# A change to a kernel

A Trainium2 kernel in raw Bass. Each change is traced through the code before it is run; then its result is given, and at the end why.

## The inputs

From the reference program:

~~~python
kernel_name = 'mk_seq_postln_d1_jaxref_r4_981e43'
~~~

The reference program's inputs, by name, type and shape:

~~~text
L0_attn_x: float32 [32, 512, 256]
L0_attn_W_attn: float32 [256, 512]
L0_attn_b_attn: float32 [512]
L0_attn_W_k2: float32 [256, 256]
L0_attn_b_k2: float32 [256]
L0_attn_W_proj: float32 [256, 256]
L0_attn_b_proj: float32 [256]
L0_ffn_router_indices: int32 [512, 2]
L0_ffn_routing_weights: float32 [512, 8]
L0_ffn_gate_up_proj: float32 [8, 256, 512]
L0_ffn_gate_up_proj_bias: float32 [8, 512]
L0_ffn_down_proj: float32 [8, 256, 256]
L0_ffn_down_proj_bias: float32 [8, 256]
~~~

## The kernel

This version passes the check below. Parts that the changes do not touch are left out, as marked.

~~~python
from contextlib import ExitStack
import numpy as np
import concourse.bass as bass
from concourse import mybir
F32 = mybir.dt.float32
F32R = mybir.dt.float32r
BF16 = mybir.dt.bfloat16
I32 = mybir.dt.int32
ALU = mybir.AluOpType
ACT = mybir.ActivationFunctionType
P = 128
HEADS, HEAD_DIM = 16, 16
GROUP = 4
GROUPS = HEADS // GROUP
UNITS = 2 * GROUPS
SLOTS = 10
LEAD = 5
HIGH, LOW = 0, 1
PARTS_Q = (HIGH, HIGH, LOW)
PARTS_K = (HIGH, LOW, HIGH)
TERMS = len(PARTS_Q)
SCORE_ROWS = TERMS * HEAD_DIM
MAX_PARTS = 2
SIDES, SIDE = 2, 64
MASKED = -1e30
LN_EPS = 1e-5
HUGE = 3e38
SWIGLU_ALPHA, LIMIT = 1.702, 7.0
KEY_BANKS = [[(h, 0, 0)] for h in range(4)] + [[(h, 3, 0), (h, 1, 128)] for h in range(4)] + [
    [(0, 2, 0), (2, 2, 256)], [(1, 2, 0), (3, 2, 256)]]
BANK_OF = {(h, kb): (n, col) for n, parts in enumerate(KEY_BANKS) for h, kb, col in parts}
MAX_BANKS = [[(h, 3, 0)] for h in (1, 0, 3, 2)] + [[(h, 2, 0), (h, 0, 384)] for h in (1, 0, 3, 2)] + [
    [(1, 1, 0), (3, 1, 256)], [(0, 1, 0), (2, 1, 256)]]
MAX_BEFORE = [sum(len(b) for b in MAX_BANKS[:n]) for n in range(SLOTS + 1)]
TRIANGLES = [(512, 2, 1), (512, 2, 1), (512, 2, 2), (512, 2, 2), (256, 4, 1)]
PIECES = {(7, 4): ("k", 0, 0), (0, 4): ("q", 0, 1), (1, 4): ("k", 1, 2), (2, 4): ("q", 1, 3),
          (4, 4): ("k2", 0, 4), (5, 4): ("k2", 1, 5)}
N_PIECES = len(PIECES)
RING, KEY_DEPTH, MAX_DEPTH, JUNK = 6, 3, 3, 2
RUNS = {0: (0, 1, 2), 3: (3, 4), 5: (5, 6, 7), 8: (8, 9)}
FFN_SLOTS = (3, 4, 5, 7, 8, 9)
USUAL = {"proj": ((3, 4), (6, 4)), "added": ((3, 5), (6, 5)), "stats": ((4, 5), (5, 5), (7, 5), (8, 1)),
         "var": ((8, 3),), "guess": ((8, 4),), "refine": ((8, 5),), "apply": ((8, 8), (11, 5), (12, 4), (13, 2)), "store": ((13, 4),)}
LAST = {"proj": ((3, 4), (4, 4)), "added": ((3, 6), (4, 6)), "stats": ((3, 8), (3, 9), (4, 8), (4, 9)),
        "var": ((5, 0),), "guess": ((5, 1),), "refine": ((5, 2),), "apply": ((5, 3), (5, 4), (5, 5), (5, 6)), "store": ((5, 7),)}
def piece_ending(place, slot, ahead, batches):
    if (place, slot) not in PIECES:
        return None
    kind, hf, turn = PIECES[place, slot]
    b = ahead + (2 if place == UNITS - 1 else 1)
    return (kind, hf, b, N_PIECES * b + turn) if 0 <= b < batches else None
def build_layer(nc, x, x_turned, w_attn, b_qk, w_k2, w_proj, b_proj,
                router_indices, routing_weights, w_up, b_up, w_down, b_down, out):
    batches, tokens, width = x.shape
    blocks = tokens // P
    halves = width // P
    pairs = HEADS // SIDES
    pairs_half = pairs // halves
    experts, _, inter2 = w_up.shape
    inter = inter2 // 2
    routed = router_indices.shape[0]
    assert (tokens, width) == (512, 256) and routed == tokens and inter == width and batches > 1
    end = UNITS * batches
    n_rows = experts * inter2 // P
    last = blocks - 1
    ctx = ExitStack()
    with ctx:
        def sb(name, shape, dt=F32):
            return ctx.enter_context(nc.sbuf_tensor(name, shape, dt))
        def ps(name, cols):
            return ctx.enter_context(nc.psum_tensor(name, [P, cols], F32))
        def sem(name):
            return ctx.enter_context(nc.semaphore(name))
        ident = sb("ident", [P, P])
        wq = [sb(f"wq_{part}", [P, halves, 2 * halves, P], F32R) for part in "hl"]
        wk2 = [sb(f"wk2_{part}", [P, halves, halves, P], F32R) for part in "hl"]
        wp = sb("wp", [P, halves, width])
        bias_qk = sb("bias_qk", [P, 3 * halves])
        bias2 = sb("bias2", [P, width])
        stacks_at = nc.sbuf_base
        stack_q = [sb(f"stack_q{i}", [P, pairs, tokens], F32R) for i in range(2)]
        stack_k = [sb(f"stack_k{i}", [P, pairs, tokens], F32R) for i in range(2)]
        stack_k2 = [sb(f"stack_k2{i}", [P, pairs, tokens], F32R) for i in range(2)]
        prob_at = nc.sbuf_base
        prob = [sb(f"prob{i}", [P, 1024]) for i in range(RING)]
        wq_full = nc.alloc_sbuf_tensor_at("wq_full", [P, halves, 2 * halves, P], F32, offset=prob_at)
        wk2_full = nc.alloc_sbuf_tensor_at("wk2_full", [P, halves, halves, P], F32, offset=prob_at + pairs * tokens)
        row_ones = [nc.alloc_sbuf_tensor_at(f"row_ones{a}", [P, 3], F32, offset=prob_at + 2 * pairs * tokens + 32 * a) for a in range(2)]
        value1 = sb("value1", [P, blocks, HEADS, HEAD_DIM + 1])
        value2 = sb("value2", [P, blocks, HEADS, HEAD_DIM + 1])
        x_in = [sb(f"x_in{i}", [P, blocks, width]) for i in range(3)]
        x_next = sb("x_next", [P, blocks, width])
        y_sum = [sb(f"y_sum{i}", [P, blocks, width]) for i in range(2)]
        y_second = [sb(f"y_second{i}", [P, blocks, GROUP, HEAD_DIM]) for i in range(2)]
        y_t = sb("y_t", [P, halves, tokens])
        x_full_at = nc.sbuf_base
        x_full = sb("x_full", [P, halves, tokens])
        x_t = [sb(f"x_t_{part}", [P, halves, tokens], F32R) for part in "hl"]
        heads_t = sb("heads_t", [P, tokens])
        part_f = [sb(f"part_f{i}", [P, tokens]) for i in range(2)]
        part_h = [sb(f"part_h{i}", [P, tokens], F32R) for i in range(2)]
        part_l = [sb(f"part_l{i}", [P, tokens], F32R) for i in range(2)]
        max_cols = [sb(f"max_cols{i}", [P, 2, SIDES, pairs, blocks]) for i in range(2)]
        neg_h = sb("neg_h", [64, P], F32R)
        neg_l = sb("neg_l", [64, P], F32R)
        mask_rows = [sb(f"mask_rows{i}", [P, tokens], BF16) for i in range(2)]
        mask_first = sb("mask_first", [P, P], BF16)
        junk = [sb(f"junk{i}", [P, tokens], BF16) for i in range(JUNK)]
        sum_floor = sb("sum_floor", [P, 1])
        rden = sb("rden", [P, blocks, GROUP])
        stats = sb("stats", [P, blocks, 6])
        mean_var = sb("mean_var", [P, blocks, 2])
        var_eps = sb("var_eps", [P, blocks])
        log_var = sb("log_var", [P, blocks])
        rstd = sb("rstd", [P, 5, blocks])
        shift = sb("shift", [P, blocks])
        x1_routed = nc.alloc_sbuf_tensor_at("x1_routed", [P, blocks, width], F32, offset=x_full_at)
        score_t = [ps(f"score_t{i}", 512) for i in range(KEY_DEPTH)]
        score = [ps(f"score{i}", 512) for i in range(MAX_DEPTH)]
        out_t = ps("out_t", 512)
# ... lines 121 to 126 left out
        s_filled = [sem(f"s_filled{i}") for i in range(4)]
        s_key, s_qry, s_pv, s_turned, s_piece, s_yt_pe, s_proj, s_neg_pe = (
            sem(f"s_{n}") for n in ("key", "qry", "pv", "turned", "piece", "yt_pe", "proj", "neg_pe"))
        s_exp, s_heads, s_full, s_yt, s_negh, s_rstd, s_apply = (
            sem(f"s_{n}") for n in ("exp", "heads", "full", "yt", "negh", "rstd", "apply"))
        s_max, s_negl, s_value1, s_floor, s_rden, s_normal, s_attended, s_stats, s_aggr = (
            sem(f"s_{n}") for n in ("max", "negl", "value1", "floor", "rden", "normal", "attended", "stats", "aggr"))
        s_mask, s_split, s_xsplit, s_value2, s_added, s_biased, s_ln = (
            sem(f"s_{n}") for n in ("mask", "split", "xsplit", "value2", "added", "biased", "ln"))
        s_fin, s_fbias = sem("s_fin"), sem("s_fbias")
        s_fup = [sem(f"s_fup{i}") for i in range(2)]
# ... lines 138 to 145 left out
        GATE, UP, DOWN = range(3)
        def over_stack(name, stack, first, shape, dt=F32):
            at = stacks_at + (2 * stack + spare) * pairs * tokens * 4 + 4 * first
            return nc.alloc_sbuf_tensor_at(name, [P, *shape], dt, offset=at)[:, :] if len(shape) == 1 else \
                nc.alloc_sbuf_tensor_at(name, [P, *shape], dt, offset=at)[:, :, :]
# ... lines 151 to 173 left out
        EXPERTS_FROM, PER_EXPERT = 10, 6
        n_steps = EXPERTS_FROM + PER_EXPERT * (experts + 1)
        step_times = [SLOTS * u + s for u in range(ffn_first, end) for s in FFN_SLOTS]
        step_times += [SLOTS * u + s for u in range(end, end + UNITS) for s in range(0, SLOTS, 2)]
        step_at = {t: i for i, t in enumerate(step_times[:n_steps])}
        tail = 0
        while SLOTS * end + tail <= max(max(step_at) + 4, SLOTS * (end + UNITS + 1)):
            tail += SLOTS
        def up_of(time):
            i = step_at.get(time, 0) - EXPERTS_FROM
            ex, k = divmod(i, PER_EXPERT)
            if i < 0 or ex >= experts or k not in (0, 1, 2, 4):
                return None
            k = (0, 1, 2, None, 3)[k]
            return ex, k // 2, k % 2
        def down_of(time):
            i = step_at.get(time, 0) - EXPERTS_FROM
            ex, k = divmod(i, PER_EXPERT)
            return (ex - 1, (k - 3) // 2) if i >= PER_EXPERT and k in (3, 5) else None
        times = range(SLOTS * (-UNITS - 2), SLOTS * end + tail)
        NORMS = batches + 1
        TWICE_SCALE, TWICE_EPS = 1.0 + LN_EPS, LN_EPS * LN_EPS
        def due(what, time):
            for b in range(max(0, time // SLOTS // UNITS - 2), min(batches, time // SLOTS // UNITS)):
                for n, (u, slot) in enumerate((LAST if b == batches - 1 else USUAL)[what]):
                    if time == SLOTS * (UNITS * (b + 1) + u) + slot:
                        return b, n
            return None
        def unit_parts(unit):
            return unit // UNITS, unit % UNITS // GROUPS, unit % GROUPS
        def refine(e, m):
            e.wait_ge(s_rstd, 2 * (m + 1))
            e.tensor_tensor(rstd[:, 1, :], rstd[:, 0, :], rstd[:, 0, :], ALU.mult).then_inc(s_ln, 1)
# ... lines 207 to 218 left out
        def guess_rstd(e, m):
            e.wait_ge(s_ln, 7 * m + 1)
            e.activation(log_var[:, :], var_eps[:, :], ACT.Ln).then_inc(s_rstd, 1)
            e.wait_ge(s_rstd, 2 * m + 1)
            e.activation(rstd[:, 0, :], log_var[:, :], ACT.Exp, scale=-0.5).then_inc(s_rstd, 1)
        def apply_norm(e, m, t, dst, src):
            if t == 0:
                e.wait_ge(s_ln, 7 * (m + 1))
            e.activation(dst[:, t, :], src[:, t, :], ACT.Identity, bias=shift[:, t:t + 1],
                         scale=rstd[:, 4, t:t + 1]).then_inc(s_apply, 1)
        def fill_stack(e, a, i):
            stack = (stack_k, stack_k2)[a][i]
            zeros = bass.AP(ident[:, :].tensor, ident[:, :].offset, [list(ident[:, :].ap[0]), [0, pairs], [0, tokens]])
            e.activation(stack[:, :, :], zeros, ACT.Identity, bias=row_ones[a][:, 2:3], scale=0.0).then_inc(s_filled[2 * a + i], 1)
        def stack_piece(e, kind, hf, b, n):
# ... lines 234 to 237 left out
            if b >= 2:
                reader = UNITS * (b - 2) + (0 if kind == "k" else GROUPS) + (hf + 1) * GROUPS // halves - 1
                e.wait_ge(s_key, SLOTS * (reader + 1))
            for part, tile in enumerate((part_h[n % 2], part_l[n % 2])):
# ... lines 242 to 248 left out
        def take_stats(e, m, t, src):
            if t == 0 and m:
                e.wait_ge(s_aggr, m)
            e.bn_stats(stats[:, t, :], src[:, t, :]).then_inc(s_stats, 1)
        def aggregate(e, m):
            e.wait_ge(s_stats, blocks * (m + 1))
            if m:
                e.wait_ge(s_ln, 7 * m)
            for t in range(blocks):
                done = e.bn_aggr(mean_var[:, t, :], stats[:, t, :])
            done.then_inc(s_aggr, 1)
        block = ctx.enter_context(nc.Block())
        @block.sync
        def _(e):
# ... lines 263 to 266 left out
            for time in times:
# ... lines 268 to 270 left out
                if (place, slot) == (7, 5) and 0 <= b < batches:
                    if b == 0:
                        e.wait_ge(s_const, 3)
                    else:
                        e.wait_ge(s_value2, GROUPS * b)
                    e.dma_start(x_next[:, 0:last, :], x[b, 1:1 + last * P, :].rearrange("(t p) c -> p t c", p=P)).then_inc(s_next, 16)
                    e.dma_start(x_next[0:P - 1, last, :], x[b, 1 + last * P:tokens, :]).then_inc(s_next, 16)
# ... lines 278 to 296 left out
                for a, b in ((0, ahead + 1), (1, ahead)):
                    if (place, slot) == ((7, 3), (3, 3))[a] and 0 <= b < batches:
# ... lines 299 to 301 left out
                        for part, tile in enumerate((neg_h, neg_l)):
                            for side in range(SIDES):
                                row = SIDE * side + SCORE_ROWS + MAX_PARTS * a + part
                                e.dma_start(stack_q[b % 2][row:row + 1, :, :].bitcast(F32),
                                            tile[32 * side:32 * (side + 1), :].bitcast(F32)).then_inc(s_maxrow[a], 16)
                now_due = due("store", time)
                if now_due:
                    b = now_due[0]
# ... lines 310 to 340 left out
                e.dma_start(out[0].rearrange("(t p) c -> p t c", p=P)[:, rows2, :], result[:, rows2, :]).then_inc(s_out, 16)
            e.wait_ge(s_out, 16 * (batches + 2))
        @block.gpsimd
        def _(e):
            e.memset(ident[:, :], 1.0).then_inc(s_const, 1)
            e.wait_ge(s_const, 1)
            e.affine_select(out=ident[:, :], in_=ident[:, :], compare_op=ALU.is_equal, fill=0.0,
                            base=0, pattern=[[1, P]], channel_multiplier=-1).then_inc(s_const, 1)
            e.memset(x_next[:, :, :], 0.0).then_inc(s_const, 1)
            e.memset(value1[:, :, :, :], 1.0).then_inc(s_const, 1)
            e.memset(value2[:, :, :, :], 1.0).then_inc(s_const, 1)
            for tile in (mask_rows[0], mask_rows[1], mask_first):
                e.memset(tile[:, :], 0.0).then_inc(s_const, 1)
            e.wait_ge(s_const, 8)
            for a in range(2):
                tri = mask_rows[a][:, tokens - P:tokens]
                e.affine_select(out=tri, in_=tri, compare_op=ALU.is_ge, fill=MASKED, base=-a, pattern=[[-1, P]],
                                channel_multiplier=1).then_inc(s_const, 1)
            e.affine_select(out=mask_first[:, :], in_=mask_first[:, :], compare_op=ALU.is_ge, fill=MASKED, base=-1,
                            pattern=[[-1, P]], channel_multiplier=1).then_inc(s_const, 1)
            for time in times:
                unit, slot = divmod(time, SLOTS)
                place, ahead = unit % UNITS, unit // UNITS
                if 0 <= unit < end and slot % 2:
                    pair = time // 2
                    step, runs, cut = TRIANGLES[slot // 2]
                    view = prob[pair % RING][:, :].rearrange("p (r s) -> p r s", s=step)[:, :, 0:cut * P]
                    e.wait_ge(s_exp, time + 1)
                    e.affine_select(out=view, in_=view, compare_op=ALU.is_ge, fill=0.0, base=-unit_parts(unit)[1],
                                    pattern=[[0, runs], [0, cut], [1, P]], channel_multiplier=-1).then_inc(s_mask, 1)
                for half in range(2):
                    if (place, slot) == ((4, 4), (7, 6))[half] and 0 <= ahead < batches:
                        rows2 = x_in[ahead % 3][:, 2 * half:2 * half + 2, :]
                        wide = bass.AP(bias2[:, :].tensor, bias2[:, :].offset, [list(bias2[:, :].ap[0]), [0, 2], [1, width]])
                        e.wait_ge(s_value1, ahead + 1)
                        if ahead == 0:
                            e.wait_ge(s_bias, 1)
                        e.tensor_tensor(rows2, rows2, wide, ALU.add).then_inc(s_biased, 1)
                for a, b in ((0, ahead + 1), (1, ahead)):
                    if (place, slot) == ((7, 2), (3, 2))[a] and 0 <= b < batches:
                        e.wait_ge(s_negh, 2 * b + a + 1)
                        e.tensor_tensor(neg_l[:, :], neg_l[:, :].bitcast(F32), neg_h[:, :].bitcast(F32), ALU.subtract).then_inc(s_negl, 1)
                ended = time - 6
                piece = piece_ending(ended // SLOTS % UNITS, ended % SLOTS, ended // SLOTS // UNITS, batches)
                if piece:
                    n, i = piece[3], piece[3] % 2
                    e.wait_ge(s_full, n + 1)
                    if n >= 2:
                        was, was_hf = [v[:2] for v in PIECES.values() if v[2] == (n - 2) % N_PIECES][0]
                        e.wait_ge(s_stack[was, was_hf], 16 * TERMS * SIDES * ((n - 2) // N_PIECES + 1))
                    e.tensor_copy(part_h[i][:, :], part_f[i][:, :]).then_inc(s_split, 1)
                    e.wait_ge(s_split, 2 * n + 1)
                    e.tensor_tensor(part_l[i][:, :], part_f[i][:, :], part_h[i][:, :].bitcast(F32), ALU.subtract).then_inc(s_split, 1)
                for c in range(halves):
                    b = ahead + 2
                    if (place, slot) == (6, (4, 7)[c]) and 0 <= b < batches:
                        if c == 0:
                            e.wait_ge(s_xt, 16 * (b + 1))
                            if b:
                                e.wait_ge(s_piece, N_PIECES * b)
                        e.tensor_copy(x_t[HIGH][:, c, :], x_full[:, c, :]).then_inc(s_xsplit, 1)
                        e.wait_ge(s_xsplit, 2 * (halves * b + c) + 1)
                        e.tensor_tensor(x_t[LOW][:, c, :], x_full[:, c, :], x_t[HIGH][:, c, :].bitcast(F32),
                                        ALU.subtract).then_inc(s_xsplit, 1)
                if (place, slot) == (7, 4) and 0 <= ahead + 1 < batches:
                    b = ahead + 1
                    if b == 0:
                        e.wait_ge(s_wproj, 32)
                        e.tensor_tensor(bias2[:, :], bias2[:, :], bias2[:, :], ALU.add).then_inc(s_bias, 1)
                    e.wait_ge(s_x, 16 * (b + 1))
                    if b:
                        e.wait_ge(s_pv, GROUP * (UNITS * (b - 1) + GROUPS))
                    e.tensor_copy(value1[:, :, :, 0:HEAD_DIM],
                                  x_in[b % 3][:, :, :].rearrange("p t (h d) -> p t h d", d=HEAD_DIM)).then_inc(s_value1, 1)
                done = unit - 2
                if slot == 2 and 0 <= done < end:
                    b, a, g = unit_parts(done)
                    chans = slice(g * GROUP * HEAD_DIM, (g + 1) * GROUP * HEAD_DIM)
                    y = y_sum[b % 2][:, :, chans].rearrange("p t (h d) -> p t h d", d=HEAD_DIM)
                    e.wait_ge(s_normal, done + 1)
                    if a:
                        if g == 0:
                            e.wait_ge(s_value2, GROUPS * (b + 1))
                        e.tensor_tensor(y, y, y_second[g % 2][:, :, :, :], ALU.add).then_inc(s_added, 1)
                    else:
                        nxt = x_next[:, :, chans].rearrange("p t (h d) -> p t h d", d=HEAD_DIM)
                        if g == 0:
                            e.wait_ge(s_next, 32 * (b + 1))
                        if b >= 1:
                            e.wait_ge(s_pv, GROUP * (UNITS * (b - 1) + GROUPS + g + 1))
                        e.tensor_tensor(value2[:, :, GROUP * g:GROUP * g + GROUP, 0:HEAD_DIM], nxt, y,
                                        ALU.subtract).then_inc(s_value2, 1)
                now_due = due("var", time)
                if now_due:
                    b = now_due[0]
                    e.wait_ge(s_aggr, b + 1)
                    e.tensor_scalar(var_eps[:, :], mean_var[:, :, 1], TWICE_SCALE if b else 1.0, TWICE_EPS if b else LN_EPS,
                                    ALU.mult, ALU.add).then_inc(s_ln, 1)
                now_due = due("refine", time)
                if now_due:
                    refine(e, now_due[0])
                made = up_of(time - 2)
                if made and made[2] == 1:
                    n = halves * made[0] + made[1]
                    e.wait_ge(s_finv, 2 * (n + 1))
                    e.tensor_tensor(sigm[n % 2], gate[n % 2], sigm[n % 2], ALU.mult).then_inc(s_fglu, 1)
            e.wait_ge(s_aggr, NORMS)
            e.tensor_scalar(var_eps[:, :], mean_var[:, :, 1], LN_EPS, None, ALU.add).then_inc(s_ln, 1)
            refine(e, NORMS - 1)
        @block.scalar
        def _(e):
            e.preload_act_table_set("natural_log_exp_and_others")
            e.wait_ge(s_ones, 4)
            fill_stack(e, 0, 0)
            fill_stack(e, 1, 0)
            for time in times:
                unit, slot = divmod(time, SLOTS)
                place, ahead = unit % UNITS, unit // UNITS
                if 0 <= unit < end:
                    pair = time // 2
                    if slot % 2 == 0 and pair >= RING:
                        u, k = divmod(pair - RING, SLOTS // 2)
                        e.wait_ge(s_pv, GROUP * u + (1, 1, 3, 3, 4)[k])
                    e.wait_ge(s_key, time + 1)
                    e.activation(prob[pair % RING][:, slot % 2 * 512:slot % 2 * 512 + 512], score_t[time % KEY_DEPTH][:, :], ACT.Exp,
                                 scale=1.0 / np.sqrt(HEAD_DIM).item()).then_inc(s_exp, 1)
                piece = piece_ending(place, slot, ahead, batches)
                if piece:
                    kind, hf, b, n = piece
                    column = {"q": hf, "k": halves + hf, "k2": 2 * halves + hf}[kind]
                    e.wait_ge(s_piece, n + 1)
                    if n == 0:
                        e.wait_ge(s_wq, 32)
                    if n >= 2:
                        e.wait_ge(s_split, 2 * (n - 1))
                    e.activation(part_f[n % 2][:, :], misc[:, :], ACT.Identity, bias=bias_qk[:, column:column + 1]).then_inc(s_full, 1)
                ended = time - 9
                piece = piece_ending(ended // SLOTS % UNITS, ended % SLOTS, ended // SLOTS // UNITS, batches)
                if piece and piece[0] == "q" and piece[2] == 0:
                    stack_piece(e, *piece)
                    fill_stack(e, piece[1], 1)
                for a, b in ((0, ahead + 1), (1, ahead)):
                    if (place, slot) == ((7, 2), (3, 2))[a] and 0 <= b < batches:
                        m = 2 * b + a
                        e.wait_ge(s_neg_pe, m + 1)
                        if m:
                            e.wait_ge(s_maxrow[1 - a], 16 * MAX_PARTS * SIDES * (b + a))
                        e.activation(neg_h[:, :], misc[0:64, 0:P], ACT.Copy, scale=-1.0)
                        e.activation(neg_l[:, :].bitcast(F32), misc[0:64, 0:P], ACT.Copy, scale=-1.0).then_inc(s_negh, 1)
                if slot == 2 and 0 <= unit - 1 < end:
                    e.wait_ge(s_pv, GROUP * unit)
                    if unit == 1:
                        e.wait_ge(s_floor, GROUP)
                    if unit >= 2:
                        e.wait_ge(s_turned, unit - 1)
                    e.activation(heads_t[:, :], out_t[:, :], ACT.Identity, bias=sum_floor[:, 0:1]).then_inc(s_heads, 1)
                for hf in range(halves):
# ... lines 498 to 503 left out
                b = ahead - 1
                now_due = due("guess", time)
                if now_due:
                    guess_rstd(e, now_due[0])
                now_due = due("apply", time)
                if now_due:
                    b, t = now_due
# ... lines 511 to 546 left out
        def _(e):
            e.wait_ge(s_const, 11)
            e.wait_ge(s_empty, 1)
            def weigh(unit, kb, first, count, start=False, stop=False):
                b, a, g = unit_parts(unit)
                value = value2 if a else value1
                for h in range(GROUP):
                    n, col = BANK_OF[h, kb]
                    pair = (SLOTS * unit + n) // 2
                    at = n % 2 * 512 + col + first - P * kb
                    if h == 0 or BANK_OF[h, kb][0] // 2 != BANK_OF[h - 1, kb][0] // 2:
                        e.wait_ge(s_mask, pair + 1)
                    done = e.matmul(out_t[32 * h:32 * h + HEAD_DIM + 1, first:first + count], value[:, kb, GROUP * g + h, :],
                                    prob[pair % RING][:, at:at + count], start=start, stop=stop, skip_group_check=True)
                done.then_inc(s_pv, 1)
            for time in times:
                unit, slot = divmod(time, SLOTS)
                place, ahead = unit % UNITS, unit // UNITS
                for at in RUNS.get(slot, ()):
                    now = SLOTS * unit + at
                    here, later = 0 <= unit < end, 0 <= unit + LEAD < end
                    if here:
                        b, a, g = unit_parts(unit)
                        if at == 0 and g == 0:
                            if b < 2:
# ... lines 572 to 575 left out
                    if later:
                        b, a, g = unit_parts(unit + LEAD)
                        number = now + SLOTS * LEAD
                        if at == 0 and g % (GROUPS // halves) == 0:
                            hf = g * halves // GROUPS
                            e.wait_ge(s_stack["q", hf], 16 * TERMS * SIDES * (b + 1))
                            e.wait_ge(s_stack["k2" if a else "k", hf], 16 * TERMS * SIDES * (b + 1))
# ... lines 583 to 585 left out
                    for i in range(2):
                        if here and i < len(KEY_BANKS[at]):
                            b, a, g = unit_parts(unit)
                            h, kb, col = KEY_BANKS[at][i]
                            pair, side = divmod(GROUP * g + h, SIDES)
# ... lines 591 to 597 left out
                        if later and i < len(MAX_BANKS[at]):
                            b, a, g = unit_parts(unit + LEAD)
                            h, qb, col = MAX_BANKS[at][i]
                            pair, side = divmod(GROUP * g + h, SIDES)
# ... lines 602 to 606 left out
                            if i == len(MAX_BANKS[at]) - 1:
                                done.then_inc(s_qry, 1)
                if slot == 2 and 0 <= unit - 1 < end:
                    weigh(unit - 1, 1, P, 3 * P)
                    weigh(unit - 1, 3, 3 * P, P)
                    weigh(unit - 1, 2, 2 * P, 2 * P, stop=True)
                for a, b in ((0, ahead + 1), (1, ahead)):
                    if (place, slot) == ((7, 2), (3, 2))[a] and 0 <= b < batches:
                        e.wait_ge(s_max, MAX_BEFORE[SLOTS] * (UNITS * b + GROUPS * (a + 1)))
                        if unit < 2:
                            e.wait_ge(s_full, min(N_PIECES * (b + 1) + (4 if a else 0), N_PIECES * batches))
                        if unit >= 2:
                            e.wait_ge(s_normal, unit - 1)
                        e.transpose(misc[0:64, 0:P], max_cols[b % 2][:, a, :, :, :].rearrange("p s h q -> p (s h q)"),
                                    ident[:, :]).then_inc(s_neg_pe, 1)
                piece = piece_ending(place, slot, ahead, batches)
                if piece:
# ... lines 624 to 630 left out
                    if unit >= 2:
                        e.wait_ge(s_normal, unit - 1)
                    if place == UNITS - 1 and ahead + 1 >= 0:
                        e.wait_ge(s_negh, 2 * ahead + 3)
# ... lines 635 to 643 left out
                if 0 <= b < batches:
                    for hf in range(halves):
                        if (place, slot) == ((1, 4), (2, 4))[hf]:
                            e.wait_ge(s_heads, min(unit, end))
                            e.wait_ge(s_added, GROUPS * b + GROUPS // halves * (hf + 1))
                            if hf:
                                e.wait_ge(s_yt, halves * b + 1)
                            for t in range(blocks):
                                done = e.transpose(out_t[:, t * P:(t + 1) * P], y_sum[b % 2][:, t, hf * P:(hf + 1) * P], ident[:, :])
                            done.then_inc(s_yt_pe, 1)
                now_due = due("proj", time)
                if now_due:
                    b, pair = now_due
                    if b == 0 and pair == 0:
                        e.wait_ge(s_wproj, 32)
                    e.wait_ge(s_yt, halves * (b + 1))
                    e.wait_ge(s_heads, min(unit, end))
                    if pair:
                        e.wait_ge(s_attended, 2 * b + 1)
# ... lines 663 to 667 left out
                    done.then_inc(s_proj, 1)
                if slot == 7 and 0 <= unit - 1 < end:
                    e.wait_ge(s_heads, unit)
                    made = piece_ending(place, 4, ahead, batches)
# ... lines 672 to 675 left out
                    elif unit >= 2:
                        e.wait_ge(s_normal, unit - 1)
                    for t in range(blocks):
                        done = e.transpose(misc[:, t * P:(t + 1) * P], heads_t[:, t * P:(t + 1) * P], ident[:, :])
                    done.then_inc(s_turned, 1)
                if slot == 9 and 0 <= unit < end:
                    b, a, g = unit_parts(unit)
                    if a:
                        e.wait_ge(s_value2, GROUPS * b + g + 1)
                    elif g == 0:
                        e.wait_ge(s_value1, b + 1)
# ... lines 687 to 694 left out
                for hf, at in ((0, X1_0), (1, X1_1)):
                    if i == at:
                        if hf == 0:
                            e.wait_ge(s_x1, 16)
                            e.wait_ge(s_max, MAX_BEFORE[SLOTS] * end)
                        for t in range(blocks):
                            done = e.transpose(banks[hf][:, t * P:(t + 1) * P], x1_routed[:, t, hf * P:(hf + 1) * P], ident[:, :])
# ... lines 702 to 722 left out
                        done.then_inc(s_fturn, 1)
                made = up_of(time)
                if made:
                    ex, fb, two = made
                    n = halves * ex + fb
                    if (fb, two) == (0, 0):
                        e.wait_ge(s_fup[ex % 2], 16 * (ex // 2 + 1))
                    if n == 0:
                        if two:
                            e.wait_ge(s_fadd, 1)
                    else:
                        e.wait_ge(s_flift if two else s_fgate, 2 * n if two else n)
                    for c in range(halves):
                        done = e.matmul(banks[two], up_w[ex % 2][:, c, 2 * P * fb + two:2 * P * (fb + 1):2], x1_t[:, c, :],
                                        start=(c == 0), stop=(c == halves - 1))
                    done.then_inc(s_fgu, 1)
                made = down_of(time)
                if made:
                    ex, pair = made
                    if pair == 0:
                        e.wait_ge(s_finner, halves * (ex + 1))
                        e.wait_ge(s_fdown[ex % 2], 16 * (ex // 2 + 1))
                        if ex == 0:
                            e.wait_ge(s_fadd, 2)
                    if (ex, pair) != (0, 0):
                        e.wait_ge(s_facc, 2 * (2 * ex + pair))
                    for j in range(2):
                        t = 2 * pair + j
                        for c in range(halves):
                            done = e.matmul(banks[DOWN][:, j * width:(j + 1) * width], inner[ex % 2][:, c, t * P:(t + 1) * P],
                                            down_w[ex % 2][:, c, :], start=(c == 0), stop=(c == halves - 1))
                    done.then_inc(s_fdn, 1)
        @block.vector
        def _(e):
            e.wait_ge(s_const, 2)
            for a in range(2):
                first = SCORE_ROWS + MAX_PARTS * a
                e.tensor_tensor(row_ones[a][:, 0:2], ident[:, first:first + 2], ident[:, SIDE + first:SIDE + first + 2],
                                ALU.add).then_inc(s_ones, 1)
                e.wait_ge(s_ones, 2 * a + 1)
                e.tensor_tensor(row_ones[a][:, 2:3], row_ones[a][:, 0:1], row_ones[a][:, 1:2], ALU.add).then_inc(s_ones, 1)
            e.memset(out_t[:, :], 0.0).then_inc(s_empty, 1)
            for i, (parts, full) in enumerate(((wq, wq_full), (wk2, wk2_full))):
                if i == 0:
                    e.wait_ge(s_wq, 32)
                else:
                    e.wait_ge(s_wk2, 16)
                    e.wait_ge(s_piece, 1)
                e.tensor_copy(parts[HIGH][:, :, :, :], full[:, :, :, :]).then_inc(s_wsplit, 1)
                e.wait_ge(s_wsplit, 2 * i + 1)
                e.tensor_tensor(parts[LOW][:, :, :, :], full[:, :, :, :], parts[HIGH][:, :, :, :].bitcast(F32),
                                ALU.subtract).then_inc(s_wsplit, 1)
            e.wait_ge(s_const, 11)
            e.memset(mask_first[0:1, 0:1], 0.0)
            e.tensor_scalar(sum_floor[:, :], ident[:, HEAD_DIM:HEAD_DIM + 1], 1e-30, None, ALU.mult).then_inc(s_floor, 1)
            for h in range(1, GROUP):
                e.wait_ge(s_floor, h)
                e.scalar_tensor_tensor(out=sum_floor[:, :], in0=ident[:, 32 * h + HEAD_DIM:32 * h + HEAD_DIM + 1], scalar=1e-30,
                                       in1=sum_floor[:, :], op0=ALU.mult, op1=ALU.add).then_inc(s_floor, 1)
            for time in times:
                unit, slot = divmod(time, SLOTS)
                place, ahead = unit % UNITS, unit // UNITS
                if 0 <= unit + LEAD < end:
                    b, a, g = unit_parts(unit + LEAD)
                    number = time + SLOTS * LEAD
                    for i, (h, qb, col) in enumerate(MAX_BANKS[slot]):
                        head, n = GROUP * g + h, P * (qb + 1)
                        mask = mask_first[:, :] if a and qb == 0 else mask_rows[a][:, tokens - n:tokens]
                        count = MAX_BEFORE[SLOTS] * (unit + LEAD) + MAX_BEFORE[slot] + i
                        if i == 0:
                            e.wait_ge(s_qry, number + 1)
                        if count >= JUNK:
                            e.wait_ge(s_max, count - JUNK + 1)
                        e.tensor_tensor_reduce(junk[count % JUNK][:, 0:n], score[number % MAX_DEPTH][:, col:col + n], mask, 1.0, -3e38,
                                               ALU.add, ALU.max, max_cols[b % 2][:, a, head % SIDES, head // SIDES, qb:qb + 1]).then_inc(s_max, 1)
                if slot == 7 and 0 <= unit - 1 < end:
                    b, a, g = unit_parts(unit - 1)
                    heads = misc[:, :].rearrange("p (t h w) -> p t h w", t=blocks, h=GROUP)
                    sums = heads[:, :, :, HEAD_DIM]
                    chans = slice(g * GROUP * HEAD_DIM, (g + 1) * GROUP * HEAD_DIM)
                    y = y_sum[b % 2][:, :, chans].rearrange("p t (h d) -> p t h d", d=HEAD_DIM)
                    wide = bass.AP(rden[:, :, :].tensor, rden[:, :, :].offset,
                                   [list(rden[:, :, :].ap[0]), [GROUP, blocks], [1, GROUP], [0, HEAD_DIM]])
                    e.wait_ge(s_turned, unit)
                    if unit - 1:
                        e.wait_ge(s_normal, unit - 1)
                    e.reciprocal(rden[:, :, :], sums).then_inc(s_rden, 1)
                    e.wait_ge(s_rden, unit)
                    if a and unit - 1 >= GROUPS + 2:
                        e.wait_ge(s_added, GROUPS * b + g - 1)
                    elif not a and g == 0 and b >= 2:
                        e.wait_ge(s_yt_pe, halves * (b - 1))
                    e.tensor_tensor(y_second[g % 2][:, :, :, :] if a else y, heads[:, :, :, 0:HEAD_DIM], wide, ALU.mult).then_inc(s_normal, 1)
                now_due = due("added", time)
                if now_due:
                    b, pair = now_due
                    rows2 = x_in[b % 3][:, 2 * pair:2 * pair + 2, :]
                    e.wait_ge(s_proj, 2 * b + pair + 1)
                    e.wait_ge(s_biased, 2 * b + pair + 1)
                    e.tensor_tensor(rows2, out_t[:, :].rearrange("p (t c) -> p t c", t=2), rows2, ALU.add).then_inc(s_attended, 1)
                now_due = due("stats", time)
                if now_due:
                    b, t = now_due
                    if t % 2 == 0:
                        e.wait_ge(s_attended, 2 * b + t // 2 + 1)
                    take_stats(e, b, t, x_in[b % 3])
                    if t == last:
                        aggregate(e, b)
                if step_at.get(time - 2) == LOADS:
                    e.wait_ge(s_fin, 64)
                    e.tensor_copy(chosen, chosen_i).then_inc(s_coef, 1)
                    for ex in range(experts):
                        e.wait_ge(s_coef, 2 * ex + 1)
                        e.tensor_scalar(same, chosen, float(ex), None, ALU.is_equal).then_inc(s_coef, 1)
                        e.wait_ge(s_coef, 2 * ex + 2)
                        e.tensor_tensor(coef[:, :, ex], same[:, :, 0], same[:, :, 1], ALU.add).then_inc(s_coef, 1)
                    e.wait_ge(s_coef, 2 * experts + 1)
                    e.tensor_tensor(coef, coef, route, ALU.mult).then_inc(s_coef, 1)
                for pair in range(2):
                    if step_at.get(time) == DOWN_BIAS + pair:
                        k, rows2 = (UP, DOWN)[pair], slice(2 * pair, 2 * pair + 2)
                        e.wait_ge(s_fturn, 5 + pair)
                        e.tensor_tensor(ffn[:, rows2, :], banks[k].rearrange("p (t c) -> p t c", t=2),
                                        x1_routed[:, rows2, :], ALU.add).then_inc(s_fadd, 1)
                made = up_of(time)
                if made:
                    ex, fb, two = made
                    n = halves * ex + fb
                    bias = up_b[:, (two * experts + ex) * halves + fb:(two * experts + ex) * halves + fb + 1]
                    if n == 0 and two == 0:
                        e.wait_ge(s_fbias, 16)
                    e.wait_ge(s_fgu, 2 * n + two + 1)
                    if n >= 2 and two == 0:
                        e.wait_ge(s_finner, n - 1)
                    if two == 0:
                        e.tensor_scalar(gate[n % 2], banks[GATE], bias, LIMIT, ALU.add, ALU.min).then_inc(s_fgate, 1)
                    else:
                        e.tensor_scalar(lift[n % 2], banks[UP], bias, LIMIT, ALU.add, ALU.min).then_inc(s_flift, 1)
                        e.wait_ge(s_flift, 2 * n + 1)
                        e.tensor_scalar(lift[n % 2], lift[n % 2], -LIMIT, 1.0, ALU.max, ALU.add).then_inc(s_flift, 1)
                made = down_of(time)
                if made:
                    ex, pair = made
                    e.wait_ge(s_fdn, 2 * ex + pair + 1)
                    if ex == 0:
                        e.wait_ge(s_fadd, pair + 1)
                    else:
                        e.wait_ge(s_facc, 2 * (2 * (ex - 1) + pair + 1))
                    for j in range(2):
                        t = 2 * pair + j
                        e.scalar_tensor_tensor(out=ffn[:, t, :], in0=banks[DOWN][:, j * width:(j + 1) * width], scalar=coef[:, t, ex:ex + 1],
                                               in1=ffn[:, t, :], op0=ALU.mult, op1=ALU.add).then_inc(s_facc, 1)
                    if ex == experts - 1:
                        for t in (2 * pair, 2 * pair + 1):
                            e.wait_ge(s_facc, 4 * ex + t + 1)
                            take_stats(e, NORMS - 1, t, ffn)
                made = up_of(time - 1)
                if made and made[2] == 1:
                    n = halves * made[0] + made[1]
                    e.wait_ge(s_fexp, n + 1)
                    e.tensor_scalar(sigm[n % 2], sigm[n % 2], HUGE, 1.0, ALU.min, ALU.add).then_inc(s_fsig, 1)
                made = up_of(time - 3)
                if made and made[2] == 1:
                    ex, fb, _two = made
# ... lines 887 to 892 left out
NAMES = ["L0_attn_x", "x_turned", "L0_attn_W_attn", "b_qk", "L0_attn_W_k2", "L0_attn_W_proj",
         "L0_attn_b_proj", "L0_ffn_router_indices", "L0_ffn_routing_weights", "L0_ffn_gate_up_proj",
         "L0_ffn_gate_up_proj_bias", "L0_ffn_down_proj", "L0_ffn_down_proj_bias"]
def by_side(a):
    lead, n = a.shape[:-1], a.shape[-1] // (HEADS * HEAD_DIM)
    a = a.reshape(*lead, n, 2, HEADS // 4, SIDES, HEAD_DIM)
    return np.moveaxis(a, -3, -1).reshape(*lead, -1)
def kernel(**inputs):
# ... lines 901 to 910 left out
    for name in NAMES:
        a = np.ascontiguousarray(laid[name])
        arrays[name] = a
        args.append(nc.dram_tensor(name, a.shape, mybir.dt.from_np(a.dtype), kind="ExternalInput").ap())
    shape = arrays["L0_attn_x"].shape
    args.append(nc.dram_tensor("layer_out", shape, F32, kind="ExternalOutput").ap())
# ... lines 917 to 920 left out
~~~

## The check

Each version is built for the chip and then run in the instruction-level simulator with its race detector on. The run must end, and the outputs must be finite and agree with the reference within bounds. A version can fail by a data race, a semaphore race, a deadlock, NaN or inf, wrong values, a read of memory that it has not written, or a refusal by the build. The simulator fills memory that was never written with NaN and refuses most reads of bytes that still belong to an earlier tile.

## Change 1, to the kernel above

~~~diff
--- before.py
+++ after.py
@@ -39,8 +39,8 @@
 RING, KEY_DEPTH, MAX_DEPTH, JUNK = 6, 3, 3, 2
 RUNS = {0: (0, 1, 2), 3: (3, 4), 5: (5, 6, 7), 8: (8, 9)}
 FFN_SLOTS = (3, 4, 5, 7, 8, 9)
-USUAL = {"proj": ((3, 4), (6, 4)), "added": ((3, 5), (6, 5)), "stats": ((4, 5), (5, 5), (7, 5), (8, 1)),
-         "var": ((8, 3),), "guess": ((8, 4),), "refine": ((8, 5),), "apply": ((8, 8), (11, 5), (12, 4), (13, 2)), "store": ((13, 4),)}
+USUAL = {"proj": ((3, 4), (6, 4)), "added": ((3, 4), (6, 4)), "stats": ((4, 4), (5, 4), (7, 4), (8, 4)),
+         "var": ((8, 5),), "guess": ((8, 6),), "refine": ((8, 7),), "apply": ((11, 3), (11, 4), (12, 3), (13, 3)), "store": ((13, 5),)}
 LAST = {"proj": ((3, 4), (4, 4)), "added": ((3, 6), (4, 6)), "stats": ((3, 8), (3, 9), (4, 8), (4, 9)),
         "var": ((5, 0),), "guess": ((5, 1),), "refine": ((5, 2),), "apply": ((5, 3), (5, 4), (5, 5), (5, 6)), "store": ((5, 7),)}
 def piece_ending(place, slot, ahead, batches):
@@ -413,7 +413,7 @@
                     e.tensor_copy(value1[:, :, :, 0:HEAD_DIM],
                                   x_in[b % 3][:, :, :].rearrange("p t (h d) -> p t h d", d=HEAD_DIM)).then_inc(s_value1, 1)
                 done = unit - 2
-                if slot == 2 and 0 <= done < end:
+                if slot == 4 and 0 <= done < end:
                     b, a, g = unit_parts(done)
                     chans = slice(g * GROUP * HEAD_DIM, (g + 1) * GROUP * HEAD_DIM)
                     y = y_sum[b % 2][:, :, chans].rearrange("p t (h d) -> p t h d", d=HEAD_DIM)
@@ -795,20 +795,21 @@
                             e.wait_ge(s_max, count - JUNK + 1)
                         e.tensor_tensor_reduce(junk[count % JUNK][:, 0:n], score[number % MAX_DEPTH][:, col:col + n], mask, 1.0, -3e38,
                                                ALU.add, ALU.max, max_cols[b % 2][:, a, head % SIDES, head // SIDES, qb:qb + 1]).then_inc(s_max, 1)
-                if slot == 7 and 0 <= unit - 1 < end:
-                    b, a, g = unit_parts(unit - 1)
+                done = unit - 2
+                if slot == 1 and 0 <= done < end:
+                    b, a, g = unit_parts(done)
                     heads = misc[:, :].rearrange("p (t h w) -> p t h w", t=blocks, h=GROUP)
                     sums = heads[:, :, :, HEAD_DIM]
                     chans = slice(g * GROUP * HEAD_DIM, (g + 1) * GROUP * HEAD_DIM)
                     y = y_sum[b % 2][:, :, chans].rearrange("p t (h d) -> p t h d", d=HEAD_DIM)
                     wide = bass.AP(rden[:, :, :].tensor, rden[:, :, :].offset,
                                    [list(rden[:, :, :].ap[0]), [GROUP, blocks], [1, GROUP], [0, HEAD_DIM]])
-                    e.wait_ge(s_turned, unit)
-                    if unit - 1:
-                        e.wait_ge(s_normal, unit - 1)
+                    e.wait_ge(s_turned, done + 1)
+                    if done:
+                        e.wait_ge(s_normal, done)
                     e.reciprocal(rden[:, :, :], sums).then_inc(s_rden, 1)
-                    e.wait_ge(s_rden, unit)
-                    if a and unit - 1 >= GROUPS + 2:
+                    e.wait_ge(s_rden, done + 1)
+                    if a and done >= GROUPS + 2:
                         e.wait_ge(s_added, GROUPS * b + g - 1)
                     elif not a and g == 0 and b >= 2:
                         e.wait_ge(s_yt_pe, halves * (b - 1))
~~~

### Trace

1. The diff, hunk by hunk.
 - `USUAL`: "added" goes from slot 5 to slot 4 of units 3 and 6. "stats" goes to slot 4 of units 4, 5, 7, 8. "var", "guess" and "refine" go to (8,5), (8,6), (8,7). "apply" goes to (11,3), (11,4), (12,3), (13,3), and "store" to (13,5). It touches `out_t`, `x_in`, `stats`, `var_eps`, `rstd`, `shift`, `s_attended`, `s_stats`, `s_ln`, `s_rstd`, `s_apply`. `LAST` is unchanged.
 - GpSimd: the `y`/`value2` step for `done = unit - 2` goes from slot 2 to slot 4 (`s_added`, `s_value2`).
 - Vector: the normalisation of unit w goes from (w+1, slot 7) to (w+2, slot 1), with its counts rewritten in `done`. It touches `misc`, `rden`, `y_sum`, `y_second`, `s_turned`, `s_rden`, `s_normal`.

2. Counts in the moved normalisation. The old code with w = unit-1 waited `s_turned >= w+1`, `s_normal >= w`, `s_rden >= w+1`. The new code has `done + 1`, `done`, `done + 1`, with done = w. First trip: done = 0 at unit 2 waits `s_turned >= 1` and skips the `s_normal` wait. Last trip: done = end-1 at unit end+1 slot 1, which lies inside `times`. The counts are equal to the old ones.

3. Is `misc` overwritten before the later read? At unit u the PE writes `misc` at slot 2 or slot 4 after `s_normal >= unit - 1`, which covers units 0..u-2. Unit u-2 is now normalised at (u,1). The slot 7 transposes wait the same count in the `elif`; the `made` branch is partly left out, but in that case the slot 4 piece has a PE wait on `s_normal` in the same unit. Each writer still waits for the reader.

4. Can the new place make a cycle? Vector at (u,1) first needs `s_qry` for slot 1, which the PE issues in `RUNS[0] = (0, 1, 2)`, ahead of its slot 2 waits. It then needs `s_turned >= u-1`, incremented by the PE at (u-1,7). Neither comes after the PE's `s_normal` wait of unit u. No cycle there.

5. GpSimd at slot 4. Unit w is normalised at (w+2,1) and added at (w+2,4). For `a == 1`, g = 1 the add falls at place 7 and g = 3 at place 1 slot 4 of the next round. The PE's yt transposes wait `s_added` of 4b+2 at (1,4) and 4b+4 at (2,4). `value2` group g is ready at place g+2, and the PE needs it at place 4+g slot 9. `y_second[g % 2]` is rewritten after `s_added >= 4b + g - 1`, which is the add two groups back. These are ordered by semaphores and reachable.

6. "added" at (3,4), the slot of "proj". Vector waits `s_proj >= 2 * b + pair + 1`. Before its projection the PE needs scores and keys up to at = 4, whose buffers were freed by maxima and exps of three banks earlier, and `s_heads`, from the ScalarE copy at slot 2. Vector has issued its slot 4 maxima before it waits. `s_biased` comes from batch b's own places 4 and 7, well before. The projection for pair 1 still waits `s_attended >= 2 * b + 1`. Closed.

7. Statistics. t = 0 at (4,4) and t = 2 at (7,4) wait `s_attended`, which "added" raises at (3,4) and (6,4). The aggregate is at (8,4), var at (8,5), guess at (8,6), refine at (8,7), apply from (11,3). The order var, guess, refine, apply is kept. The six `s_ln` increments of refine are partly left out, but the function itself is unchanged.

8. Does `due` still give each batch its own step? It loops over b upward and returns on the first match: `if time == SLOTS * (UNITS * (b + 1) + u) + slot: return b, n`. So two batches must never match one time for one `what`. In the middle of the run, batches b and b+1 on `USUAL` differ by 8 units: apply units 11, 12, 13 against 19, 20, 21. No match.

9. The end of the run, where b = batches-2 uses `USUAL` and b = batches-1 uses `LAST`. The unit of a `USUAL` step is 8(batches-1)+u and of a `LAST` step 8·batches+u, so `USUAL` u matches `LAST` u-8. The old apply (13,2) mapped to (5,2), while `LAST["apply"]` is (5,3), (5,4), (5,5), (5,6): no match. The new apply (13,3) maps to (5,3), which is exactly `LAST`'s first entry.

10. With batches = 2 as numbers: end = 16, and the time is unit 21 slot 3, i.e. 213. `time // SLOTS // UNITS` is 21 // 8 = 2, so b runs over 0, 1. b = 0 with u = 13 gives 10·(8+13)+3 = 213 and returns (0, 3). b = 1 with u = 5 gives 10·(16+5)+3 = 213 and is never reached. For any batches > 1 the same arithmetic holds. The apply of (batches-1, t = 0) is dropped.

11. Do other keys collide? Store (13,5) maps to (5,5), and `LAST` has (5,7). Apply (11,3), (11,4), (12,3) map to (3,3), (3,4), (4,3), not in `LAST`'s apply. Guess (8,6) maps to (0,6), `LAST` (5,1). Only that one apply is lost.

12. What goes with the lost call? `apply_norm` holds `if t == 0: e.wait_ge(s_ln, 7 * (m + 1))`, the only printed wait that orders ScalarE after the refined `rstd[:, 4, ...]` and `shift`. At (5,4) ScalarE runs t = 1 for m = batches-1 with no wait. Its last related wait is `s_ln >= 7 * m + 1` in `guess_rstd` at (5,1), which is met by "var" alone. The refine of m on GpSimd is issued at (5,2) and itself waits `s_rstd >= 2 * (m + 1)` from ScalarE.

13. Could something else order the two? At units >= end the attention exps are over. Any feed-forward waits on ScalarE would have to lead back through GpSimd's refine; part of that code is left out, and no printed line does so. The Trainium skill's overview says that the engines run in parallel and meet only through semaphores. So the write of `rstd[4]`/`shift` by GpSimd and the read by ScalarE for t = 1..3 are unordered. The code that consumes apply is not needed for this: the access happens during the run.

14. The second consequence: `s_apply` gets 4·batches-1 increments instead of 4·batches at that point, so a wait by a store or by the final norm for the full count would starve. Those waits are in left-out lines (store body at 310-340). Row block 0 of the last batch would also stay un-normalised.

15. Weighing. Hunks two and three hold. The `USUAL` collision is certain for every batch count. Its first effect in time is the unordered read of `shift`/`rstd` at (end+5, slot 4); starvation of the last store or of the end of the kernel comes later, and wrong values after that. The forecast is a data race, with a hang as the nearest alternative.

Verdict before the run: it fails with a data race (chance of passing: 4 in 100).

### Result

The version failed with a data race.

~~~text
RaceCondition: Single-core race (core 0)
WRITE(rstd) without proper synchronization with prior op READ(rstd) which is Activation instruction #3456, but this WRITE is only synchronized with Activation instructions through #3455.
Prior Instruction I-16481 : ACT Activation out=[dt.float32@x_in1_set+256:[[1024, 128], [1, 256]]] in=[dt.float32@x_in1_set+256:[[1024, 128], [1, 256]], dt.float32@shift_set+1:[[4, 128], [1, 1]], dt.float32@rstd_set+17:[[20, 128], [1, 1]], 0] func=ActivationFunctionType.Identity  update:S[s_apply]++1
Current Instruction I-7854 :  PL TensorTensor wait:S[s_apply]>=124 out=[dt.float32@rstd_set+16:[[20, 128], [1, 4]]] in=[dt.float32@rstd_set+12:[[20, 128], [1, 4]], dt.float32@rstd_set:[[20, 128], [1, 4]]] op=AluOpType.mult  update:S[s_ln]++1
~~~

## Trying a fix

Steps 9, 10 and 12 found this. Refine's `s_apply >= 124` (4·31) is met before Activation #3456, the last batch's t = 1, reads `rstd` at offset 17; its t = 0 wait was shadowed by `(13, 3)`. That entry needs a time outside `LAST["apply"]`; `(13, 2)` also precedes the store.

~~~diff
--- before.py
+++ after.py
@@ -41,5 +41,5 @@
 FFN_SLOTS = (3, 4, 5, 7, 8, 9)
 USUAL = {"proj": ((3, 4), (6, 4)), "added": ((3, 4), (6, 4)), "stats": ((4, 4), (5, 4), (7, 4), (8, 4)),
-         "var": ((8, 5),), "guess": ((8, 6),), "refine": ((8, 7),), "apply": ((11, 3), (11, 4), (12, 3), (13, 3)), "store": ((13, 5),)}
+         "var": ((8, 5),), "guess": ((8, 6),), "refine": ((8, 7),), "apply": ((11, 3), (11, 4), (12, 3), (13, 2)), "store": ((13, 5),)}
 LAST = {"proj": ((3, 4), (4, 4)), "added": ((3, 6), (4, 6)), "stats": ((3, 8), (3, 9), (4, 8), (4, 9)),
         "var": ((5, 0),), "guess": ((5, 1),), "refine": ((5, 2),), "apply": ((5, 3), (5, 4), (5, 5), (5, 6)), "store": ((5, 7),)}
~~~

`(13, 2)` maps to `(5, 2)`, which `LAST["apply"]` lacks, so the last batch gets its t = 0 call and its wait for `s_ln >= 7 * (m + 1)` again, and `s_apply` its full count. No other key collides. The other moves ran through nearly all batches before the message; what remains is the tail after unit end + 5, partly left out, where a hidden second fault is possible but unlikely. Chance of passing: 90 in 100.

The patched version passed the check.

The run confirms that with `(13, 2)` the race is gone and nothing later fails, the left-out tail included; the patched version was not run on a chip. It cures the fault. It gives up one moved entry, which returns to its old slot, and keeps the rest of the change. Moving the times of `LAST["apply"]` clear of (5,3) is another place to mend.

## Why change 1 failed

The deciding rule is in the code of `due`: one (b, n) per time and `what`, the earliest matching batch first. Before the change the old (13,2) fell on (5,2), free in `LAST["apply"]`. A chip is harmed too: the Trainium skill says engines run in parallel and synchronise only through semaphores, so unrefined values can be read, and block 0 of the last batch is never normalised.

The trace in hindsight. The deciding steps 9, 10 and 12 hold: 9 and 10 found the shared time and the batch that `due` returns, and step 12 named the lost `s_ln` wait and the t = 1 read. Step 13 rested partly on left-out ScalarE lines; the result settles that nothing there ordered the pair. Step 14's starved `s_apply` wait and un-normalised block were never reached, because the race ended the run; the patched version has neither, since all four applies of the last batch happen. The moved normalisation and add of steps 3 and 5 stay in the patched version, which passes.

To carry over. When a schedule table moves and a lookup returns only the first match per time, map each usual entry of the next-to-last batch onto the last batch's table (here, subtract 8 units). An equal (unit, slot) under the same key drops a call and any wait inside it; equal times under different keys do not collide.
